# A change to a kernel

A Trainium2 kernel in raw Bass. Each change is traced through the code before it is run; then its result is given, and at the end why.

## The inputs

From the reference program:

~~~python
kernel_name = 'mk_gnn_preln_d4_gnn_r8_8dee88'
~~~

The reference program's inputs, by name, type and shape:

~~~text
x: float32 [12500, 128]
src: int32 [200000]
dst: int32 [200000]
edge_attr_128: float32 [200000, 128]
edge_weight: float32 [200000]
L0_gnn_u: float32 [1, 16]
L0_gnn_W1: float32 [272, 1024]
L0_gnn_b1: float32 [1024]
L0_gnn_W2: float32 [1024, 128]
L0_gnn_b2: float32 [128]
L1_gnn_w: float32 [128, 128]
L1_gnn_w_r: float32 [128, 128]
L1_gnn_att_w: float32 [384]
L1_gnn_loop_w: float32 [128, 128]
L2_gnn_W_src: float32 [128, 128]
L2_gnn_b_src: float32 [128]
L2_gnn_W_dst: float32 [128, 128]
L2_gnn_b_dst: float32 [128]
L3_gnn_batch_ptr: int32 [9]
L3_gnn_W_rel: float32 [128, 128]
L3_gnn_b_rel: float32 [128]
L3_gnn_W_root: float32 [128, 128]
L3_gnn_gamma: float32 [128]
L3_gnn_beta: float32 [128]
~~~

## The kernel

This version passes the check below. Parts that the changes do not touch are left out, as marked.

~~~python
import concourse.bass as bass
from concourse import mybir
from contextlib import ExitStack
F32 = mybir.dt.float32
I32 = mybir.dt.int32
U32 = mybir.dt.uint32
BF16 = mybir.dt.bfloat16
ALU = mybir.AluOpType
ACT = mybir.ActivationFunctionType
AX = mybir.AxisListType.X
D = 128
BE = 512
# ... lines 13 to 15 left out
CT = 13
CE = CT * 128
# ... lines 18 to 20 left out
def gnn(nc, x, src, dst, ea, ew, u, W1, b1, W2, b2, w, w_r, att, loop_w, Ws, bs, Wd, bd_,
        Wrel, brel, Wroot, gamma, beta, out):
    NN, NE = x.shape[0], src.shape[0]
    NBF = (NE - 4 * TP) // BE
    NR = NBF + 1
    NW = (NN + 127) // 128
# ... lines 27 to 33 left out
    NCK = (NE + CE - 1) // CE
# ... lines 35 to 37 left out
    NPC = 4 * NCK
    NITQ = (((NE + 3 * NCK * NW) // 4 + 127 * NW + 127) // 128 + UN - 1) // UN
    NBQ = NITQ * UN
    assert CE + 3 * 98 <= 4 * BE and NCK <= 128 and NITQ <= 128 and NBP >= 24 and NITQ >= 3
    def dram(name, shape, dt=F32):
        return nc.dram_tensor(name, shape, dt, kind="Internal").ap()
# ... lines 44 to 57 left out
    NC = max(NN + 132, 12632)
    AREA = sb("AREA", [128, 3 * NC])
# ... lines 60 to 65 left out
    GS = sb("GS", [128, UN, 4, TW])
    XR = sb("XR", [128, max(UN * BE, 4 * NPC, 5 * NBQ, 2 * NR * 4)])
    RNG = sb("RNG", [128, max(2 * NR, 8 * NCK, 2 * NBQ) + 2], I32)
    ID = sb("ID", [128, 128])
    IDB = sb("IDB", [128, 128], BF16)
    ONE = sb("ONE", [128, 128])
    ONB = sb("ONB", [128, 128], BF16)
    IO = sb("IO", [128, 128])
    IOB = sb("IOB", [128, 128], BF16)
# ... lines 75 to 78 left out
    GF = GS[:].rearrange("p s r f -> p (s r f)")
    PS = top.enter_context(nc.psum_tensor("PS", [128, 8, 512], F32))
# ... lines 81 to 84 left out
    class Phase:
# ... lines 86 to 90 left out
        def sem(self, name):
            if name not in self.s:
                nsem[0] += 1
                self.s[name] = nc.alloc_semaphore(name=f"{name}_{nsem[0]}")
            return self.s[name]
        def on(self, eng):
            def add(f):
                self.q[eng].append(f)
                return f
            return add
        def tile(self, shape, dt=F32, name="w"):
            self.nt += 1
            nsem[0] += 1
            return self.ctx.enter_context(nc.sbuf_tensor(f"{name}{nsem[0]}", shape, dt))
        def run(self):
# ... lines 106 to 114 left out
            nc.clear_and_free_semaphores(list(self.s.values()))
            nc.all_engine_barrier()
    def chain(e, sem):
        n = [0]
        def link(ins):
            n[0] += 1
            ins.then_inc(sem, 1)
            e.wait_ge(sem, n[0])
        return link
# ... lines 124 to 127 left out
    def p_const():
# ... lines 129 to 132 left out
        def _(e):
            link = chain(e, z)
            e.iota(IO[:], [[1, 128]], base=0, channel_multiplier=0, allow_small_or_imprecise_dtypes=True)
            e.iota(IP[:], [[0, 1]], base=0, channel_multiplier=1, allow_small_or_imprecise_dtypes=True)
            e.memset(ONE[:], 1.0)
            link(e.memset(ID[:], 0.0))
            link(e.affine_select(out=ID[:], in_=ID[:], compare_op=ALU.not_equal, fill=1.0, base=0,
                                 pattern=[[-1, 128]], channel_multiplier=1))
        @p.on("sync")
        def _(e):
            e.wait_ge(zr, 1)
            k = 0
            for t in (t2d, t3d, t4d):
                for o in range(NN, NX, 128):
                    m = min(128, NX - o)
                    e.dma_start(t[o:o + m, :], ZT[0:m, :]).then_inc(zr, 16)
                    k += 1
            e.wait_ge(zr, 1 + 16 * k)
        @p.on("vector")
        def _(e):
            e.memset(ZT[:], 0.0).then_inc(zr, 1)
            e.memset(DIN[:], 0.0)
            e.memset(DOUT[:], 0.0)
            e.memset(RNG[:], 0)
            e.wait_ge(z, 2)
            e.tensor_copy(IDB[:], ID[:])
            e.tensor_copy(ONB[:], ONE[:])
            e.tensor_copy(IOB[:], IO[:]).then_inc(c, 1)
            e.wait_ge(c, 1)
        p.run()
    def turn_rows(p, ready, pairs):
        tr, cp = p.sem("tr"), p.sem("cp")
        jobs = [(f, t, ci, r) for f, t in pairs for ci in range(NCH) for r in range(4)]
        @p.on("tensor")
        def _(e):
            e.wait_ge(*ready)
            for k, (f, t, ci, r) in enumerate(jobs):
                n = chunks[ci][1]
                if k >= 8:
                    e.wait_ge(cp, k - 7)
                v = f[0:n, ci, :].rearrange("b (p r) -> b r p", r=4)[:, r, :]
                e.transpose(PS[:, k % 8, 0:n], v, ID[0:n, 0:n]).then_inc(tr, 1)
        @p.on("vector")
        def _(e):
            for k, (f, t, ci, r) in enumerate(jobs):
                c0, n = chunks[ci]
                e.wait_ge(tr, k + 1)
                o = t.rearrange("p (b r) -> p b r", r=4)[:, c0:c0 + n, r]
                e.tensor_copy(o, PS[:, k % 8, 0:n]).then_inc(cp, 1)
            e.wait_ge(cp, len(jobs))
    def load_list(p, keys, full):
# ... lines 184 to 188 left out
        ld, st, dv, rs = (p.sem(n) for n in ("ld", "st", "dv", "rs"))
        nld = [0]
        @p.on("sync")
        def _(e):
            def put(o, i):
                e.dma_start(o, i).then_inc(ld, 16)
# ... lines 195 to 205 left out
        def _(e):
            e.wait_ge(ld, 16 * nld[0])
# ... lines 208 to 223 left out
        def _(e):
            e.wait_ge(dv, 3)
            for ci, (c0, n) in enumerate(chunks):
                e.dma_start(rngd[c0:c0 + n, :], rg[0:n, ci, :]).then_inc(st, 16)
            e.wait_ge(st, 16 * NCH)
            e.dma_start(RNG[0:1, 0:2 * NR], rngd.rearrange("(o r) t -> o (r t)", o=1)).then_inc(rs, 16)
            e.wait_ge(rs, 16)
        turn_rows(p, (dv, 3), [(fl[2], keys)] + [(fl[i], t) for i, t in full])
    B0 = AREA[:, NC:2 * NC]
    _o = [0]
    def take(n, dt=F32):
        v = B0[:, _o[0]:_o[0] + n]
        _o[0] += n
        return v if dt == F32 else v.bitcast(dt)
    MP = take(5 * NPC)
    SI = take(NPC, I32)
    V3 = take(128)
    HTS = take(1056)
# ... lines 242 to 248 stand in the diff
    YT = AREA[:, 2 * NC + 5300:3 * NC]
    assert _o[0] <= NC
    X0 = AREA[:, 0:NC]
    def p_lists():
        p = Phase()
        SF = AB[:, 0, NR * 4:NR * 8]
        load_list(p, KLD, [(1, SF)])
        @p.on("vector")
        def _(e):
            e.tensor_copy(IDX, SF).then_inc(p.sem("ix"), 1)
            e.wait_ge(p.sem("ix"), 1)
        p.run()
    def p_cells():
        p = Phase()
# ... lines 263 to 280 stand in the diff
            def put(o, i):
                e.dma_start(o, i).then_inc(ld, 16)
                nld[0] += 1
            for t, d in ((SI_, src), (DI_, dst), (EWC, ew)):
                if n > 1:
                    put(t[0:n - 1, :], d[0:(n - 1) * CE].rearrange("(c k) -> c k", k=CE))
                put(t[n - 1:n, 0:NL], d[(n - 1) * CE:NE].rearrange("(c k) -> c k", c=1))
            for o in range(NL, CE, NL):
                m = min(NL, CE - o)
                put(DI_[n - 1:n, o:o + m], dst[(n - 1) * CE:(n - 1) * CE + m].rearrange("(c k) -> c k", c=1))
            if NL < CE:
                e.wait_ge(pz, 2)
                put(SI_[n - 1:n, NL:CE], PADI[:, 0:CE - NL])
# ... lines 294 to 300 stand in the diff
            e.wait_ge(st, 32)
        @p.on("gpsimd")
# ... lines 303 to 313 stand in the diff
            for a, v in ((0, COP), (3, EWE)):
                for i in range(3):
                    if k:
                        e.wait_ge(wp, k)
                    e.tensor_copy(fv[:, :, a + i], v).then_inc(wp, 1)
                    k += 1
                    if i < 2:
                        e.wait_ge(wp, k)
                        e.tensor_tensor(v, v, fv[:, :, a + i], ALU.subtract).then_inc(wp, 1)
                        k += 1
            e.wait_ge(wp, k)
        @p.on("vector")
        def _(e):
            link = chain(e, dv)
            e.wait_ge(ld, 16 * nld[0])
            link(e.tensor_copy(DF[0:n], DI_[0:n]))
# ... lines 330 to 336 stand in the diff
            link(e.tensor_scalar(DF[0:n], DF[0:n], mn[0:n, 0:1], None, ALU.subtract))
# ... lines 338 to 366 stand in the diff
            link(e.tensor_tensor_scan(TBI[:], ONS[:], TB[:], 0.0, ALU.mult, ALU.add))
            link(e.tensor_tensor(TB[:], TBI[:], TB[:], ALU.subtract))
            link(e.scalar_tensor_tensor(out=DQ[0:n], in0=TB[0:n], scalar=128.0, in1=PRE[0:n], op0=ALU.mult, op1=ALU.add))
            link(e.tensor_tensor(DQ[0:n], DQ[0:n], LBG[0:n], ALU.subtract))
            e.tensor_copy(DD[0:n, 0:1], DQ[0:n, 0:1])
            link(e.tensor_tensor(DD[0:n, 1:98], DQ[0:n, 1:98], DQ[0:n, 0:97], ALU.subtract))
            e.nop().then_inc(mm, 1)
            e.wait_ge(mm, 4)
            e.tensor_copy(LBT[0:98, :], PS[0:98, 4, 0:n])
            e.tensor_copy(TBT[0:98], PS[0:98, 6, 0:1])
            link(e.tensor_copy(DT[0:98], PS[0:98, 5, 0:n]))
            d3 = DD3.rearrange("p (k t) -> p t k", t=3) if (3 * NCK) % 2 == 0 else DD3[:, 0:3 * NCK].rearrange("p (k t) -> p t k", t=3)
# ... lines 379 to 381 left out
            link(e.tensor_tensor(DR[1][0:98], DR[0][0:98], d3[0:98, 1, :], ALU.subtract))
            e.tensor_copy(d3[0:98, 2, :], DR[1][0:98])
            link(e.tensor_scalar(WG[0:98], IOX[0:98], TBT[0:98, 0:1], None, ALU.is_ge))
            e.nop().then_inc(mm, 1)
            e.wait_ge(mm, 6)
            for q in range(0, NBQ, 512):
                m = min(512, NBQ - q)
                i = e.tensor_scalar(IOX[:, q:q + m], PS[:, 6 + q // 512, 0:m], float(NW - 1), None, ALU.min)
            link(i)
            o = RNG[64:65, 0:2 * NBQ].rearrange("o (b t) -> o b t", t=2)
            e.tensor_scalar(o[:, :, 0], IOX[64:65, :], 128.0, None, ALU.mult)
            e.tensor_scalar(o[:, :, 1], IOX[64:65, :], 128.0, 1.0, ALU.mult, ALU.add)
# ... lines 394 to 412 stand in the diff
            e.transpose(PS[0:98, 4, 0:n], LBG[0:n], ID[0:n, 0:n])
            e.transpose(PS[0:98, 5, 0:n], DD[0:n], ID[0:n, 0:n])
            e.transpose(PS[0:98, 6, 0:128], TBI[:], ID[:]).then_inc(mm, 1)
            e.wait_ge(mm, 5)
            for q in range(0, NBQ, 512):
# ... lines 418 to 495 stand in the diff
    def p_perm():
        p = Phase()
        n = NCK
        y0 = NPC + 4
        PIH = [YT[:, y0 + 832 * i:y0 + 832 * i + 832].bitcast(BF16).rearrange("p (t k) -> p t k", k=128) for i in range(3)]
        y0 += 3 * 832
        OHG = [YT[:, y0 + 256 * i:y0 + 256 * i + 256].bitcast(BF16) for i in range(2)]
        y0 += 512
        OH6 = [YT[:, y0 + 104 * i:y0 + 104 * i + 104].bitcast(BF16).rearrange("p (t k) -> p t k", k=16) for i in range(3)]
        y0 += 312
        PAY = [YT[:, y0 + 624 * i:y0 + 624 * i + 624].bitcast(BF16).rearrange("p (t k f) -> p t k f", k=16, f=6)
               for i in range(3)]
        IOG = YT[:, y0 + 1872:y0 + 2384]
        h6, py, ph, og, mp, mg, ev, io, eg = (p.sem(k) for k in ("h6", "py", "ph", "og", "mp", "mg", "ev", "io", "eg"))
        @p.on("gpsimd")
        def _(e):
            e.iota(IOG, [[1, 512]], base=0, channel_multiplier=0, allow_small_or_imprecise_dtypes=True).then_inc(io, 1)
            fv = FLD.rearrange("p (c t f) -> p c t f", t=CT, f=6)
            for c in range(n):
                e.wait_ge(h6, c + 1)
                if c >= 3:
                    e.wait_ge(mp, c - 2)
                e.tensor_tensor(PAY[c % 3], OH6[c % 3].unsqueeze(3).to_broadcast([128, CT, 16, 6]),
                                fv[:, c, :, :].unsqueeze(2).to_broadcast([128, CT, 16, 6]), ALU.mult).then_inc(py, 1)
        @p.on("vector")
        def _(e):
            e.wait_ge(io, 1)
            lv = LP.rearrange("p (c t) -> p c t", t=CT)
            for c in range(n):
                if c >= 3:
                    e.wait_ge(py, c - 2)
                e.tensor_tensor(OH6[c % 3], IOB[:, 0:16].unsqueeze(1).to_broadcast([128, CT, 16]),
# ... lines 528 to 537 stand in the diff
            for q in range(0, n, 42):
                m = min(42, n - q)
                e.wait_ge(mg, q + m)
                e.tensor_reduce(GQR[:, 4 * q:4 * q + 4 * m], PS[:, 4 + q // 42, 0:12 * m].rearrange("p (k t) -> p k t", t=3),
                                AX, ALU.add).then_inc(eg, 1)
            e.wait_ge(eg, (n + 41) // 42)
        @p.on("tensor")
        def _(e):
            for c in range(n):
                e.wait_ge(ph, c + 1)
                e.wait_ge(py, c + 1)
                if c >= 4:
                    e.wait_ge(ev, c - 3)
# ... lines 551 to 561 left out
        def _(e):
            for c in range(n):
                e.wait_ge(mp, c + 1)
                e.activation(PRAW[:, 96 * c:96 * c + 96], PS[:, c % 4, 0:96], ACT.Copy).then_inc(ev, 1)
            e.wait_ge(ev, n)
        p.run()
    def p_post():
# ... lines 569 to 581 left out
        GL, PRI, VM, GF_, T1, T2 = (XR[:, NPC * i:NPC * i + NPC] for i in range(6))
        GI, TI, TJ = (GF[:, NPC * i:NPC * i + NPC].bitcast(I32) for i in range(3))
        g, dv, st, tp, cp, pf, ac = (p.sem(k) for k in ("g", "dv", "st", "tp", "cp", "pf", "ac"))
        mv = MP.rearrange("p (b t) -> p b t", t=5)
        @p.on("gpsimd")
        def _(e):
            v = PF.rearrange("p (b t) -> p b t", t=5)
            e.memset(v[:, :, 0:4], 255.0).then_inc(pf, 1)
            e.memset(v[:, :, 4], 0.0).then_inc(pf, 1)
            e.iota(GL, [[0, NCK], [128, 4]], base=0, channel_multiplier=1, allow_small_or_imprecise_dtypes=True)
            e.iota(PRI, [[128, NPC]], base=0, channel_multiplier=1, allow_small_or_imprecise_dtypes=True).then_inc(g, 1)
        @p.on("sync")
        def _(e):
            e.wait_ge(pf, 2)
            e.dma_start(keyd[0:128 * NBQ, :].rearrange("(p b) t -> p (b t)", p=128), PF).then_inc(st, 16)
            e.wait_ge(dv, 4)
            e.dma_start(kpd, KF).then_inc(st, 16)
            e.wait_ge(ac, 1)
            e.dma_start(ewpd, EWS).then_inc(st, 16)
            e.wait_ge(dv, 13)
            e.dma_start(gqd, GI).then_inc(st, 16)
            e.wait_ge(cp, 32)
            for i in range(2):
                e.dma_start(rowspd[i].rearrange("(c k) -> c k", c=n), RT[i][0:n].rearrange("c j r k -> c (j r k)")).then_inc(st, 16)
            e.wait_ge(st, 96)
# ... lines 607 to 636 left out
        def _(e):
            e.wait_ge(dv, 8)
            k = 0
            for f in (LOF, HIF):
                v = f.rearrange("p (c j r) -> p j r c", j=4, r=4)
                for j in range(4):
                    for r_ in range(4):
                        if k >= 8:
                            e.wait_ge(cp, k - 7)
                        e.transpose(PS[0:n, k % 8, 0:128], v[:, j, r_, :], ID[:]).then_inc(tp, 1)
                        k += 1
        @p.on("scalar")
        def _(e):
            e.wait_ge(dv, 1)
            e.activation(EWS, S2[:, :, 1], ACT.Copy).then_inc(ac, 1)
            k = 0
            for i in range(2):
                for j in range(4):
                    for r_ in range(4):
                        e.wait_ge(tp, k + 1)
                        e.activation(RT[i][0:n, j, r_, :], PS[0:n, k % 8, 0:128], ACT.Copy).then_inc(cp, 1)
                        k += 1
            e.wait_ge(cp, 32)
# ... lines 660 to 678 left out
    def edge_pass(p, nb, tail, width, part, keys, feats, ready, rstep, ACC, weight=None, count=False, srel=False):
        acc, mmd, oh, bd, dv, kx = (p.sem(n) for n in ("acc", "mmd", "oh", "bd", "dv", "kx"))
# ... lines 681 to 684 left out
        if srel:
            SF = [p.tile([128, 4]) for _ in range(2)]
            JK = [p.tile([128, 4, 128]) for _ in range(2)]
# ... lines 688 to 698 left out
        def _(e):
# ... lines 700 to 705 left out
            nu, na, nk, wp = (reg(e, x_) for x_ in ("nu", "na", "nk", "wp"))
# ... lines 707 to 733 left out
            def step(b, s, it, last):
                lo, hi = get(b, s, it, last)
                kl = keys[:, bass.ds(b * 4, 4)]
                with e.If(lo + width < hi):
                    e.wait_ge(kx, e.snap(nk))
                    linked(e.tensor_scalar(KX[:], kl, float(width), None, ALU.subtract))
                    with e.Fori(lo + width, hi, width) as wv:
                        e.wait_ge(kx, e.snap(nk))
                        sel(e, s, KX[:], b).then_inc(oh, 1)
# ... lines 743 to 746 left out
                sel(e, s, kl, b).then_inc(oh, 1)
# ... lines 748 to 764 left out
        def _(e):
            e.wait_ge(dv, 1)
# ... lines 767 to 772 left out
            def unit(s, m):
                k = e.snap(ku)
                e.wait_ge(oh, k)
# ... lines 776 to 796 left out
        if count:
            @p.on("scalar")
            def _(e):
                e.activation(R[0:1, :], ONE[0:1, 0:1].to_broadcast([1, NC]), ACT.Copy, scale=0.0).then_inc(rz, 1)
# ... lines 801 to 806 left out
                def again(s):
                    k = e.snap(kb)
                    e.wait_ge(oh, k)
                    e.wait_ge(mmd, k)
                    e.activation(SELB[:], SEL[s % 2][:], ACT.Copy).then_inc(ohb, 1)
                    e.reg_add(kb, kb, 1)
                def step(b, s, it, last):
# ... lines 814 to 819 left out
                    if srel:
                        e.wait_ge(sr, b + 1)
                        e.activation(SREL[:, bass.ds(b * 4, 4)], SF[s % 2][:], ACT.Copy).then_inc(sk, 1)
# ... lines 823 to 866 left out
        def _(e):
            for b in range(nb):
                s = b % UN
                if b >= UN:
                    e.wait_ge(bd, b - UN + 2)
                e.indirect_dma_start(GF[:, 512 * s:512 * s + 512], None, buf,
                                     bass.IndirectOffsetOnAxis(ap=idx[:, b:b + 1].bitcast(U32), axis=0)
                                     ).then_inc(ready[s], 16)
            for s in range(UN):
                e.wait_ge(ready[s], 16 * ((nb - 1 - s) // UN + 1))
        return ready
    def p_l0():
# ... lines 879 to 883 left out
        def _(e):
            for b in range(NBP):
                if b >= 12:
                    e.wait_ge(sc[b % 12], 16 * (b // 12))
                e.indirect_dma_start(keyd, bass.IndirectOffsetOnAxis(ap=SI[:, b:b + 1].bitcast(U32), axis=0),
                                     MP[:, 5 * b:5 * b + 5], None).then_inc(sc[b % 12], 16)
            for i in range(12):
                e.wait_ge(sc[i], 16 * ((NBP - 1 - i) // 12 + 1))
# ... lines 892 to 898 left out
    class Norm:
        def __init__(self, p, tag):
            self.p, self.t = p, tag
            self.st = [p.tile([128, 4, 6]) for _ in range(2)]
# ... lines 903 to 938 left out
    def l0_nodes(p):
# ... lines 940 to 958 left out
        t0, c0, ph, hd, py, pb = (p.sem(k) for k in ("t0", "c0", "ph", "hd", "py", "pb"))
# ... lines 960 to 1001 left out
        def _(e):
# ... lines 1003 to 1016 left out
            def mlp(g):
# ... lines 1018 to 1031 left out
                e.matmul(PS[0:n, 2, :], ONE[0:1, 0:n], B2[:].unsqueeze(1).to_broadcast([1, 4, D]), start=True, stop=False,
                         skip_group_check=True)
# ... lines 1034 to 1153 left out
    def p_flag():
# ... lines 1155 to 1157 left out
        def _(e):
            e.memset(R[32:33, :], M0).then_inc(p.sem("mi"), 1)
            e.memset(R[64:65, :], 0.0).then_inc(p.sem("mi"), 1)
            e.wait_ge(p.sem("mi"), 2)
# ... lines 1162 to 1177 left out
        ld, pr = p.sem("ld"), p.sem("pr")
        @p.on("sync")
        def _(e):
            e.dma_start(sdf.rearrange("(o f) -> o f", o=1), R[0:1, :]).then_inc(ld, 16)
            e.wait_ge(ld, 16)
            e.dma_start(T[:], sdf.rearrange("(p f) -> p f", p=8)).then_inc(ld, 16)
            e.wait_ge(pr, 1)
            for i in range(3):
                e.dma_start(sdd[i].rearrange("(p f) -> p f", p=8), Q[i][:]).then_inc(ld, 16)
            e.wait_ge(ld, 80)
        p.run()
    def p_l1():
# ... lines 1190 to 1305 left out
        def need(e, sem, b, back=0, more=0):
# ... lines 1307 to 1534 left out
        def _(e):
            for t, d in zip(raw, specs):
                e.dma_start(t[:], d).then_inc(wl, 16)
            for t, d in zip(rw, rows):
                e.dma_start(t[:], d.rearrange("(o f) -> o f", o=1)).then_inc(wl, 16)
        n = len(specs) + len(rows)
        @p.on("tensor")
        def _(e):
            e.wait_ge(wl, 16 * n)
            for k, t in enumerate(raw):
                if k:
                    e.wait_ge(wc, k)
                e.transpose(PS[:, 7, 0:128], t[:], ID[:]).then_inc(wt, 1)
            for k, t in enumerate(rw):
                e.wait_ge(wc, len(raw) + k)
                e.matmul(PS[:, 7, 0:128], ONE[0:1, :], t[:], start=True, stop=True).then_inc(wt, 1)
        @p.on("vector")
        def _(e):
            for k, t in enumerate(done + rep):
                e.wait_ge(wt, k + 1)
                e.tensor_copy(t[:], PS[:, 7, 0:128]).then_inc(wc, 1)
        return raw, done, rw, rep, wc, n
    def nodes(p, xin, hin, xout, turned, mm, evac, combine, finish, souts, ready, norm="act"):
        xl, gl = [p.sem(f"xl{i}") for i in range(3)], [p.sem(f"gl{i}") for i in range(3)]
        tp_, tc, pmm, ev, cb, fi = (p.sem(k) for k in ("tp", "tc", "pmm", "ev", "cb", "fi"))
        nr = Norm(p, "q")
        st = [[p.sem(f"st{a}_{i}") for i in range(3)] for a in range(len(souts) + 1)]
# ... lines 1562 to 1681 left out
    def p_l1_nodes():
        p = Phase()
        raw, wt_, _, _, wc, nw = weights(p, [w, w_r])
# ... lines 1685 to 1691 left out
        ll, wp, wq, dv, rin, rdn = (p.sem(k) for k in ("ll", "wp", "wq", "dv", "rin", "rdn"))
        cc, mkd = p.sem("cc"), p.sem("mkd")
        cn = [0]
# ... lines 1695 to 1708 left out
        def _(e):
            e.wait_ge(ll, 16)
            e.wait_ge(wc, nw)
            e.matmul(PS[:, 7, 0:128], raw[0][:], LW[:], start=True, stop=True).then_inc(wp, 1)
        @p.on("scalar")
        def _(e):
            e.wait_ge(rin, 1)
            e.activation(TMP[:], TMP[:], ACT.Sqrt).then_inc(rdn, 1)
# ... lines 1717 to 1733 left out
        def mm(e, g, n):
# ... lines 1735 to 1775 left out
    def p_keys():
# ... lines 1777 to 1779 left out
        ld, dv, tp, cp, st = (p.sem(k) for k in ("ld", "dv", "tp", "cp", "st"))
# ... lines 1781 to 1783 left out
        def _(e):
            e.dma_start(QA, keyd[0:128 * NBQ, :].rearrange("(p b) t -> p (b t)", p=128)).then_inc(ld, 16)
            e.dma_start(KP, kpd).then_inc(ld, 16)
            e.dma_start(GQ, gqd).then_inc(ld, 16)
            e.wait_ge(cp, 4 * UN)
            e.dma_start(rowsqd.rearrange("(i s) k -> i (s k)", s=UN), RT.rearrange("i s r k -> i (s r k)")).then_inc(st, 16)
            e.wait_ge(st, 16)
            e.wait_ge(ld, 48)
        @p.on("vector")
        def _(e):
            e.wait_ge(ld, 48)
            e.tensor_copy(KQ.rearrange("p (b r) -> p b r", r=4), qv[:, :, 0:4])
            e.tensor_copy(GP, qv[:, :, 4]).then_inc(dv, 1)
        @p.on("tensor")
        def _(e):
            e.wait_ge(dv, 1)
            for k in range(4 * UN):
                if k >= 8:
                    e.wait_ge(cp, k - 7)
                e.transpose(PS[0:NITQ, k % 8, 0:128], kv[:, k // 4, k % 4, :], ID[:]).then_inc(tp, 1)
        @p.on("scalar")
        def _(e):
            for k in range(4 * UN):
                e.wait_ge(tp, k + 1)
                e.activation(RT[:, k // 4, k % 4, :], PS[0:NITQ, k % 8, 0:128], ACT.Copy).then_inc(cp, 1)
            e.wait_ge(cp, 4 * UN)
# ... lines 1810 to 1819 left out
    def past(e, sem, b, back, each=1):
# ... lines 1821 to 1823 left out
    def produce_q(table):
# ... lines 1825 to 1837 left out
        ra, rb, kb, oh, gm, ev = (p.sem(k) for k in ("ra", "rb", "kb", "oh", "gm", "ev"))
        st = [p.sem(f"st{s}") for s in range(UN)]
# ... lines 1840 to 1922 left out
    UP = 8
    def produce_p(table):
# ... lines 1925 to 1939 left out
        tb, kb, oh, gm, ev, k2, fl, pq = (p.sem(k) for k in ("tb", "kb", "oh", "gm", "ev", "k2", "fl", "pq"))
        un, bg, gl, gr_, gs, pc = (p.sem(k) for k in ("un", "bg", "gl", "gr", "gs", "pc"))
        st = [p.sem(f"st{s}") for s in range(UP)]
# ... lines 1943 to 1972 left out
        def _(e):
# ... lines 1974 to 1993 left out
            with e.Else():
                def unit(b, wv, n):
                    e.wait_ge(un, n)
                    e.dma_start(TS[0], table[bass.ds(wv, 128), :]).then_inc(gl, 16)
                    e.dma_start(RW[0][:, 0, :], bv[:, bass.ds(b, 1), :].rearrange("d b k -> d (b k)")).then_inc(gr_, 16)
                def after(b, n):
                    e.wait_ge(un, n)
                    e.dma_start(pv[bass.ds(b, 1)].rearrange("b p k -> (b p) k"), OUT[0]).then_inc(gs, 16)
                e.nop().then_inc(gs, 16)
                units(e, unit, None, after)
                e.wait_ge(gs, 16 * NBP + 16)
        @p.on("gpsimd")
        def _(e):
# ... lines 2007 to 2021 left out
            with e.Else():
                def unit(b, wv, n):
                    e.wait_ge(gl, n * 16)
# ... lines 2025 to 2028 left out
        def _(e):
            f = flag(e)
            with e.If(f <= 128):
                def step(b, s, it):
                    e.wait_ge(gm, b + 1)
                    past(e, st[s], it, 1, 16)
                    e.activation(OUT[s], PS[:, 2 + s % 2, :], ACT.Copy).then_inc(ev, 1)
# ... lines 2036 to 2039 left out
        def _(e):
            sv = RNG[32:33, 0:8 * NCK].rearrange("o (c t) -> o c t", t=8)
            e.tensor_tensor(SP_[32:33, :], sv[:, :, 1], sv[:, :, 0], ALU.subtract).then_inc(fl, 1)
# ... lines 2043 to 2045 left out
            e.tensor_reduce(FL[0:1, 0:1], SP_[32:33, :], AX, ALU.max).then_inc(fl, 1)
# ... lines 2047 to 2051 left out
            with e.If(f <= 128):
                def step(b, s, it):
                    e.wait_ge(kb, b + 1)
                    past(e, gm, b, 2)
                    e.tensor_scalar(OHT[s % 2], PS[:, s % 2, :], IP[:, 0:1], None, ALU.is_equal).then_inc(oh, 1)
                peeled(e, NBP, UP, step)
            with e.Else():
                e.nop().then_inc(un, 1)
                def first(b):
                    e.wait_ge(gs, b * 16 + 16)
# ... lines 2062 to 2065 left out
                def unit(b, wv, n):
                    e.wait_ge(kb, n)
                    e.wait_ge(pq, n + b)
                    e.tensor_scalar(OHT[0], PS[:, 0, :], PC[:, 0:1], None, ALU.is_equal).then_inc(oh, 1)
                    e.wait_ge(oh, n)
# ... lines 2071 to 2076 left out
        def _(e):
# ... lines 2078 to 2085 left out
            with e.If(f <= 128):
# ... lines 2087 to 2090 left out
                def step(b, s, it):
# ... lines 2092 to 2096 left out
                    e.wait_ge(oh, b + 1)
# ... lines 2098 to 2102 left out
            with e.Else():
                def unit(b, wv, n):
                    e.wait_ge(gr_, n * 16)
                    e.matmul(PS[:, 0, :], K2, RW[0][:, 0, :], start=True, stop=True).then_inc(kb, 1)
                    e.wait_ge(oh, n)
# ... lines 2108 to 2116 left out
            def _(e):
                for g in range(NG - 1):
                    e.dma_start(flat(HK[g], grows[g]), rowsl(h2d, g)).then_inc(p.sem("hk"), 16)
                if NG > 1:
                    e.wait_ge(p.sem("hk"), 16 * (NG - 1))
        if weight is not None:
            @p.on("sync")
            def _(e):
                e.dma_start(weight, ewpd).then_inc(p.sem("wl"), 16)
            @p.on("vector")
            def _(e):
                e.wait_ge(p.sem("wl"), 16)
# ... lines 2129 to 2133 left out
            def _(e):
                e.wait_ge(p.sem("edone"), 1)
        p.run()
    def p_l2f():
# ... lines 2138 to 2142 left out
    def p_out_degrees():
# ... lines 2144 to 2146 left out
        mm, dg, rt, dv, sc, ro = (p.sem(k) for k in ("mm", "dg", "rt", "dv", "sc", "ro"))
        ld, st, sa = p.sem("ld"), p.sem("st"), p.sem("sa")
        HB = HK + [GF[:, 0:512].rearrange("p (j f) -> p j f", j=4)]
        @p.on("tensor")
        def _(e):
            for g in range(NG):
                n = grows[g]
                for j in range(4):
                    i = e.matmul(PS[0:n, 6, 4 * g + j:4 * g + j + 1], jp(R[0:1, :], g)[:, j, :], ONE[0:1, 0:1],
                                 start=True, stop=True)
            i.then_inc(mm, 1)
        @p.on("scalar")
        def _(e):
# ... lines 2160 to 2162 left out
            for g in range(1, NG, 3):
                e.wait_ge(ld, 16)
# ... lines 2165 to 2169 left out
        def _(e):
            e.dma_start(flat(HB[NG - 1], grows[NG - 1]), rowsl(h2d, NG - 1)).then_inc(ld, 16)
            a, b = 0, 0
            for g in range(NG):
# ... lines 2174 to 2179 left out
                e.dma_start(rowsl(t3d, g), flat(HB[g], grows[g])).then_inc(st, 16)
            e.wait_ge(st, 16 * NG)
        @p.on("vector")
        def _(e):
            link = chain(e, dv)
            n, c = grows[NG - 1], 4 * (NG - 1)
            e.wait_ge(mm, 1)
# ... lines 2187 to 2195 left out
            e.wait_ge(ld, 16)
# ... lines 2197 to 2205 left out
    def p_l2_nodes():
        p = Phase()
        raw, mats, _, rep, wc, nw = weights(p, [Ws, Wd], [bs, bd_])
        Q, P2S, TY = p.tile([128, 4, D]), p.tile([128, 4, D]), p.tile([1, 1])
        dv, cc = p.sem("dv"), p.sem("cc")
        @p.on("vector")
        def _(e):
            link = chain(e, dv)
            e.wait_ge(wc, nw)
            e.tensor_scalar(mats[0][:], mats[0][:], 0.5, None, ALU.mult)
            e.tensor_scalar(mats[1][:], mats[1][:], 0.5, None, ALU.mult)
            link(e.tensor_tensor(rep[0][:], rep[0][:], rep[1][:], ALU.add))
            link(e.tensor_scalar(rep[0][:], rep[0][:], 0.5, None, ALU.mult))
        def mm(e, g, n):
# ... lines 2220 to 2228 left out
        def combine(e, g, n):
# ... lines 2230 to 2235 left out
            e.tensor_tensor(Q[0:n], Q[0:n], rep[0][0:n].unsqueeze(1).to_broadcast([n, 4, D]), ALU.add).then_inc(cc, 1)
# ... lines 2237 to 2240 left out
        nodes(p, x2d, None, x3d, False, mm, evac, combine, finish, [(t4d, HO, p.sem("q5"))], (dv, 2))
# ... lines 2242 to 2245 left out
    def p_l3_nodes():
# ... lines 2247 to 2249 left out
        dv, ff = p.sem("dv"), p.sem("ff")
        @p.on("vector")
        def _(e):
            link = chain(e, dv)
            e.wait_ge(wc, nw)
            link(e.tensor_scalar(RC[:], DIN[:], 1.0, None, ALU.max))
            e.tensor_tensor(mats[1][:], mats[1][:], ID[:], ALU.add)
            link(e.reciprocal(RC[:], RC[:]))
        def mm(e, g, n):
# ... lines 2259 to 2274 left out
        def finish(e, g, n, nr):
            s = g % 2
            Y = SC[s][0:n]
            for j in range(4):
                i = e.tensor_scalar(Y[:, j, :], Y[:, j, :], nr.rs[s][0:n, j:j + 1], nr.nm[s][0:n, j:j + 1],
                                    ALU.mult, ALU.add)
            i.then_inc(nr.f, 1)
            e.wait_ge(nr.f, g + 1)
            e.tensor_tensor(Y, Y, rep[1][0:n].unsqueeze(1).to_broadcast([n, 4, D]), ALU.mult).then_inc(ff, 1)
            e.wait_ge(ff, 2 * g + 1)
            e.tensor_tensor(Y, Y, rep[2][0:n].unsqueeze(1).to_broadcast([n, 4, D]), ALU.add).then_inc(ff, 1)
            e.wait_ge(ff, 2 * g + 2)
            return e.scalar_tensor_tensor(out=TO[s][0:n], in0=Y, scalar=0.0, in1=XT3[g % 3][0:n],
# ... lines 2288 to 2294 stand in the diff
        "L0_gnn_b2", "L1_gnn_w", "L1_gnn_w_r", "L1_gnn_att_w", "L1_gnn_loop_w", "L2_gnn_W_src", "L2_gnn_b_src",
        "L2_gnn_W_dst", "L2_gnn_b_dst", "L3_gnn_W_rel", "L3_gnn_b_rel", "L3_gnn_W_root", "L3_gnn_gamma",
        "L3_gnn_beta"]
def kernel(**inputs):
    import numpy as _np
    import concourse.bacc as _bacc
    from concourse import mybir as _mybir
    from concourse.bass_utils import run_bass_kernel_spmd as _run
    nc = _bacc.Bacc("TRN2", target_bir_lowering=False, num_devices=1, dynamic_dma_scratch_size=8192)
    arrays, args = {}, []
    for name in _INS:
        a = _np.ascontiguousarray(inputs[name])
# ... lines 2307 to 2313 left out
~~~

## The check

Each version is built for the chip and then run in the instruction-level simulator with its race detector on. The run must end, and the outputs must be finite and agree with the reference within bounds. A version can fail by a data race, a semaphore race, a deadlock, NaN or inf, wrong values, a read of memory that it has not written, or a refusal by the build. The simulator fills memory that was never written with NaN and refuses most reads of bytes that still belong to an earlier tile.

## Change 1, to the kernel above

~~~diff
--- before.py
+++ after.py
@@ -242,7 +242,7 @@
     H1S = take(512)
     LISTEND = _o[0]
     AWP, COP, EWE, WP, LP = (take(NCK * CT) for _ in range(5))
-    LB4, LBT = AREA[:, 2 * NC + 5000:2 * NC + 5098], AREA[:, 2 * NC + 5100:2 * NC + 5100 + NCK]
+    LBT = AREA[:, 2 * NC + 5100:2 * NC + 5100 + NCK]
     DD3 = AREA[:, 2 * NC:2 * NC + (3 * NCK + 1) // 2].bitcast(BF16)
     LOWB = AREA[:, 2 * NC + 200:2 * NC + 264].bitcast(BF16)
     FLD = AREA[:, 2 * NC + 264:2 * NC + 264 + 3 * NCK * CT].bitcast(BF16)
@@ -263,18 +263,11 @@
         n = NCK
         S, DI, AWC, COC, EWC, DF, CSF = (X0[:, CE * i:CE * i + CE] for i in range(7))
         SI_, DI_ = S.bitcast(I32), DI.bitcast(I32)
-        AWB = YT[:, 0:CE // 2].bitcast(BF16)
-        JK = [YT[:, CE // 2 * (i + 1):CE // 2 * (i + 2)].bitcast(BF16) for i in range(4)]
         PADI, PADZ = (AREA[0:1, 2 * NC + 264 + CE * i:2 * NC + 264 + CE * (i + 1)] for i in range(2))
         PADI = PADI.bitcast(I32)
-        LOWF, IOX = p.tile([128, 128]), p.tile([128, NBQ])
-        CNT, NGR, LBI, LBG, TB, TBI, PRE, DQ, DD, ONS = (p.tile([128, 98]) for _ in range(10))
-        CTI, DT, WG = p.tile([128, 98], I32), p.tile([128, NCK]), p.tile([128, NBQ], BF16)
-        DR, TBT = [p.tile([128, NCK]) for _ in range(2)], p.tile([128, 1])
         mn, mx, rg = p.tile([128, 1]), p.tile([128, 1]), p.tile([128, 8], I32)
         wr, at3 = p.tile([128, 128]), p.tile([128, 1])
-        ld, lw, pz, g, dv, cn, mm, tp, cp, st, wp = (p.sem(k) for k in (
-            "ld", "lw", "pz", "g", "dv", "cn", "mm", "tp", "cp", "st", "wp"))
+        ld, lw, pz, dv, mm, tp, cp, st, wp = (p.sem(k) for k in ("ld", "lw", "pz", "dv", "mm", "tp", "cp", "st", "wp"))
         nld = [0]
         @p.on("sync")
         def _(e):
@@ -294,7 +287,7 @@
                 put(EWC[n - 1:n, NL:CE], PADZ[:, 0:CE - NL])
             e.dma_start(wr[:], w_r).then_inc(lw, 16)
             e.dma_start(at3[:], att[2 * D:3 * D].rearrange("(p o) -> p o", o=1)).then_inc(lw, 16)
-            e.wait_ge(dv, 11)
+            e.wait_ge(dv, 9)
             e.dma_start(rngp, rg[0:n, :]).then_inc(st, 16)
             e.wait_ge(st, 16)
             e.dma_start(RNG[32:33, 0:8 * n], rngp.rearrange("(o c) t -> o (c t)", o=1)).then_inc(st, 16)
@@ -303,11 +296,6 @@
         def _(e):
             e.memset(PADI, 127 * 128).then_inc(pz, 1)
             e.memset(PADZ, 0.0).then_inc(pz, 1)
-            e.memset(LOWF[:], 1.0).then_inc(g, 1)
-            e.wait_ge(g, 1)
-            e.affine_select(out=LOWF[:], in_=LOWF[:], compare_op=ALU.is_gt, fill=0.0, base=0,
-                            pattern=[[1, 128]], channel_multiplier=-1).then_inc(g, 1)
-            e.iota(IOX[:], [[1, NBQ]], base=0, channel_multiplier=0, allow_small_or_imprecise_dtypes=True).then_inc(g, 1)
             e.wait_ge(cp, 3 * CT)
             k = 0
             fv = FLD.rearrange("p (k t) -> p k t", t=6)
@@ -330,7 +318,6 @@
             link(e.tensor_scalar(DI_[0:n], SI_[0:n], 127, None, ALU.bitwise_and))
             link(e.tensor_scalar(SI_[0:n], SI_[0:n], 7, None, ALU.arith_shift_right))
             e.tensor_copy(AWC[0:n], SI_[0:n])
-            e.tensor_copy(AWB[0:n], SI_[0:n])
             e.tensor_copy(CSF[0:n], DI_[0:n])
             e.tensor_reduce(mn[0:n], DF[0:n], AX, ALU.min)
             link(e.tensor_reduce(mx[0:n], DF[0:n], AX, ALU.max))
@@ -338,29 +325,171 @@
             link(e.scalar_tensor_tensor(out=COC[0:n], in0=DF[0:n], scalar=256.0, in1=CSF[0:n], op0=ALU.mult, op1=ALU.add))
             link(e.tensor_scalar(CSF[0:n], AWC[0:n], 127.0, None, ALU.is_lt))
             link(e.scalar_tensor_tensor(out=COC[0:n], in0=COC[0:n], scalar=1.0, in1=CSF[0:n], op0=ALU.add, op1=ALU.mult))
-            link(e.memset(CNT[:], 0.0))
             for j in range(4):
                 e.tensor_copy(rg[0:n, 2 * j:2 * j + 1], mn[0:n])
                 i = e.tensor_scalar(rg[0:n, 2 * j + 1:2 * j + 2], mx[0:n], 1.0, None, ALU.add)
             link(i)
+            e.wait_ge(mm, 1)
+            link(e.tensor_copy(V3, PS[:, 7, 0:128]))
+        @p.on("tensor")
+        def _(e):
+            e.wait_ge(dv, 8)
+            k = 0
+            for a in (AWC, COC, EWC):
+                if a is COC:
+                    e.wait_ge(dv, 9)
+                for t in range(CT):
+                    if k >= 4:
+                        e.wait_ge(cp, k - 3)
+                    e.transpose(PS[:, k % 4, 0:n], a[0:n, 128 * t:128 * t + 128], ID[0:n, 0:n]).then_inc(tp, 1)
+                    k += 1
+            e.wait_ge(lw, 32)
+            e.matmul(PS[:, 7, 0:128], at3[:, 0:1].to_broadcast([128, 128]), wr[:], start=True, stop=True).then_inc(mm, 1)
+        @p.on("scalar")
+        def _(e):
+            k = 0
+            for t_ in (AWP, COP, EWE):
+                for t in range(CT):
+                    e.wait_ge(tp, k + 1)
+                    e.activation(t_.rearrange("p (c t) -> p t c", t=CT)[:, t, :], PS[:, k % 4, 0:n], ACT.Copy).then_inc(cp, 1)
+                    k += 1
+            e.wait_ge(cp, 3 * CT)
+        p.run()
+    NGA = X0[:, 0:98 * NCK]
+    nid = dram("nid", (NCK * 98,))
+    def p_rank():
+        p = Phase()
+        n, k5 = NCK, 5
+        W = 98 * k5
+        OHA = [YT[:, 637 * i:637 * i + 637].bitcast(BF16).rearrange("p (t a) -> p t a", a=98) for i in range(2 * k5)]
+        TM = [GF[:, 1274 * i:1274 * i + 1274].rearrange("p (t a) -> p t a", a=98) for i in range(2)]
+        MSK, LBI = XR[:, 0:W], XR[:, W:2 * W]
+        SUM = [XR[:, 2 * W + W * i:3 * W + W * i] for i in range(2)]
+        CTI = XR[:, 4 * W:5 * W].bitcast(I32)
+        LOWF = p.tile([128, 128])
+        oh, tt, rk, ga, gs, sm, sl, dv, g, lb, st = (p.sem(k) for k in (
+            "oh", "tt", "rk", "ga", "gs", "sm", "sl", "dv", "g", "lb", "st"))
+        sets = [list(range(c, min(n, c + k5))) for c in range(0, n, k5)]
+        @p.on("gpsimd")
+        def _(e):
+            e.memset(MSK, 1.0).then_inc(g, 1)
+            e.memset(LOWF[:], 1.0).then_inc(g, 1)
+            e.wait_ge(g, 2)
+            e.memset(MSK.rearrange("p (c a) -> p c a", a=98)[:, :, 0], 0.0)
+            e.affine_select(out=LOWF[:], in_=LOWF[:], compare_op=ALU.is_gt, fill=0.0, base=0,
+                            pattern=[[1, 128]], channel_multiplier=-1).then_inc(g, 1)
+        @p.on("sync")
+        def _(e):
+            e.wait_ge(gs, 5 * len(sets))
+            e.dma_start(nid.rearrange("(o k) -> o k", o=1), NGA[0:1, :]).then_inc(st, 16)
+            e.wait_ge(st, 16)
+        @p.on("vector")
+        def _(e):
+            e.wait_ge(g, 3)
+            e.tensor_copy(LOWB, LOWF[:]).then_inc(lb, 1)
+            gl = chain(e, gs)
+            def hot(c):
+                if c >= 2 * k5:
+                    e.wait_ge(rk, c - 2 * k5 + 1)
+                    e.wait_ge(sm, c - 2 * k5 + 1)
+                e.tensor_tensor(OHA[c % (2 * k5)], IOB[:, 0:98].unsqueeze(1).to_broadcast([128, CT, 98]),
+                                AWP[:, CT * c:CT * c + CT].unsqueeze(2).to_broadcast([128, CT, 98]), ALU.is_equal
+                                ).then_inc(oh, 1)
+            def pick(c, q):
+                if c >= 2:
+                    e.wait_ge(sl, c - 1)
+                v = SUM[q % 2][:, 98 * (c % k5):98 * (c % k5) + 98]
+                e.tensor_tensor(TM[c % 2], OHA[c % (2 * k5)], v.unsqueeze(1).to_broadcast([128, CT, 98]), ALU.mult
+                                ).then_inc(sm, 1)
+                e.wait_ge(sm, c + 1)
+                e.tensor_reduce(LP[:, CT * c:CT * c + CT], TM[c % 2], AX, ALU.add).then_inc(sl, 1)
+            def begins(q):
+                m = 98 * len(sets[q])
+                ng = NGA[:, W * q:W * q + m]
+                e.wait_ge(tt, sets[q][-1] + 1)
+                gl(e.tensor_scalar(CTI[:, 0:m], PS[:, q % 2, 0:m], 3.0, None, ALU.add))
+                gl(e.tensor_scalar(CTI[:, 0:m], CTI[:, 0:m], 2, None, ALU.arith_shift_right))
+                gl(e.tensor_copy(ng, CTI[:, 0:m]))
+                gl(e.tensor_tensor_scan(LBI[:, 0:m], MSK[:, 0:m], ng, 0.0, ALU.mult, ALU.add))
+                gl(e.tensor_tensor(LBI[:, 0:m], LBI[:, 0:m], ng, ALU.subtract))
+                e.wait_ge(rk, sets[q][-1] + 1)
+                if q >= 2:
+                    e.wait_ge(sm, sets[q - 2][-1] + 1)
+                e.scalar_tensor_tensor(out=SUM[q % 2][:, 0:m], in0=LBI[:, 0:m], scalar=4.0, in1=PS[:, 2 + q % 2, 0:m],
+                                       op0=ALU.mult, op1=ALU.add).then_inc(ga, 1)
+                e.wait_ge(ga, q + 1)
+            for c in sets[0]:
+                hot(c)
+            for q in range(len(sets)):
+                if q + 1 < len(sets):
+                    for c in sets[q + 1]:
+                        hot(c)
+                begins(q)
+                for c in sets[q]:
+                    pick(c, q)
+            e.wait_ge(sl, n)
+            link = chain(e, dv)
+            k = NCK * CT
+            av, wv = AWP.rearrange("p (c t) -> p c t", t=CT), WP.rearrange("p (c t) -> p c t", t=CT)
+            link(e.memset(WP, 0.0))
+            for d in range(1, CT):
+                q = X0[:, (d % 2) * k:(d % 2 + 1) * k].rearrange("p (c t) -> p c t", t=CT)[:, :, d:CT]
+                link(e.tensor_tensor(q, av[:, :, d:CT], av[:, :, 0:CT - d], ALU.is_equal))
+                link(e.tensor_tensor(wv[:, :, d:CT], wv[:, :, d:CT], q, ALU.add))
+            PO, T1 = X0[:, 0:k].bitcast(I32), X0[:, k:2 * k].bitcast(I32)
+            T2 = X0[:, 2 * k:3 * k].bitcast(I32)
+            link(e.tensor_tensor(LP, LP, WP, ALU.add))
+            link(e.tensor_copy(PO, LP))
+            link(e.tensor_scalar(T1, PO, 2, 127, ALU.arith_shift_right, ALU.bitwise_and))
+            link(e.tensor_copy(WP, T1))
+            link(e.tensor_scalar(T2, PO, 9, None, ALU.arith_shift_right))
+            link(e.tensor_scalar(T2, T2, 2, None, ALU.arith_shift_left))
+            link(e.tensor_scalar(T1, PO, 3, None, ALU.bitwise_and))
+            link(e.tensor_tensor(T1, T1, T2, ALU.add))
+            link(e.tensor_copy(LP, T1))
+        @p.on("tensor")
+        def _(e):
+            e.wait_ge(lb, 1)
+            for q, s in enumerate(sets):
+                if q >= 2:
+                    e.wait_ge(ga, q - 1)
+                for c in s:
+                    o = 98 * (c % k5)
+                    e.wait_ge(oh, c + 1)
+                    for v, b, sem_ in ((ONB[:], 0, tt), (LOWB, 2, rk)):
+                        for t in range(CT):
+                            i = e.matmul(PS[:, b + q % 2, o:o + 98], v, OHA[c % (2 * k5)][:, t, :], start=(t == 0),
+                                         stop=(t == CT - 1), skip_group_check=True)
+                        i.then_inc(sem_, 1)
+        p.run()
+    def p_bases():
+        p = Phase()
+        n = NCK
+        LOWF, IOX = p.tile([128, 128]), p.tile([128, NBQ])
+        NGR, LBI, LBG, TB, TBI, PRE, DQ, DD, ONS = (p.tile([128, 98]) for _ in range(9))
+        CTI, DT, WG = p.tile([128, 98], I32), p.tile([128, NCK]), p.tile([128, NBQ], BF16)
+        DR, TBT = [p.tile([128, NCK]) for _ in range(2)], p.tile([128, 1])
+        ld, g, dv, mm = (p.sem(k) for k in ("ld", "g", "dv", "mm"))
+        @p.on("sync")
+        def _(e):
+            e.dma_start(NGR[0:n], nid.rearrange("(c a) -> c a", a=98)).then_inc(ld, 16)
+        @p.on("gpsimd")
+        def _(e):
+            e.memset(LOWF[:], 1.0).then_inc(g, 1)
+            e.wait_ge(g, 1)
+            e.affine_select(out=LOWF[:], in_=LOWF[:], compare_op=ALU.is_gt, fill=0.0, base=0,
+                            pattern=[[1, 128]], channel_multiplier=-1).then_inc(g, 1)
+            e.iota(IOX[:], [[1, NBQ]], base=0, channel_multiplier=0, allow_small_or_imprecise_dtypes=True).then_inc(g, 1)
+        @p.on("vector")
+        def _(e):
+            link = chain(e, dv)
+            e.wait_ge(ld, 16)
+            e.wait_ge(g, 3)
             link(e.memset(ONS[:], 1.0))
-            for a in range(NW):
-                if a >= 4:
-                    e.wait_ge(cn, a - 3)
-                e.tensor_scalar(JK[a % 4][0:n], AWB[0:n], float(a), None, ALU.is_equal, ALU.add,
-                                accum_out=CNT[0:n, a:a + 1]).then_inc(cn, 1)
-            e.wait_ge(cn, NW)
-            e.wait_ge(g, 3)
-            e.tensor_copy(LOWB, LOWF[:])
-            link(e.tensor_scalar(CTI[0:n], CNT[0:n], 3.0, None, ALU.add))
-            link(e.tensor_scalar(CTI[0:n], CTI[0:n], 2, None, ALU.arith_shift_right))
-            link(e.tensor_copy(NGR[0:n], CTI[0:n]))
             link(e.tensor_tensor_scan(LBI[0:n], ONS[0:n], NGR[0:n], 0.0, ALU.mult, ALU.add))
             link(e.tensor_tensor(LBG[0:n], LBI[0:n], NGR[0:n], ALU.subtract))
-            link(e.tensor_scalar(LB4[0:n], LBG[0:n], 4.0, None, ALU.mult))
             e.wait_ge(mm, 2)
             link(e.tensor_scalar(CTI[:], PS[:, 4, 0:98], 127.0, None, ALU.add))
-            e.tensor_copy(V3, PS[:, 7, 0:128])
             e.tensor_copy(PRE[0:n], PS[0:n, 5, 0:98])
             link(e.tensor_scalar(CTI[:], CTI[:], 7, None, ALU.arith_shift_right))
             link(e.tensor_copy(TB[:], CTI[:]))
@@ -394,19 +523,8 @@
             link(e.tensor_scalar(RNG[96:97, 0:NBQ], IOX[96:97, :], 384.0, None, ALU.mult))
         @p.on("tensor")
         def _(e):
-            e.wait_ge(dv, 8)
-            k = 0
-            for a in (AWC, COC, EWC):
-                if a is COC:
-                    e.wait_ge(dv, 9)
-                for t in range(CT):
-                    if k >= 4:
-                        e.wait_ge(cp, k - 3)
-                    e.transpose(PS[:, k % 4, 0:n], a[0:n, 128 * t:128 * t + 128], ID[0:n, 0:n]).then_inc(tp, 1)
-                    k += 1
-            e.wait_ge(lw, 32)
-            e.matmul(PS[:, 7, 0:128], at3[:, 0:1].to_broadcast([128, 128]), wr[:], start=True, stop=True)
-            e.wait_ge(dv, 17)
+            e.wait_ge(ld, 16)
+            e.wait_ge(g, 3)
             e.matmul(PS[:, 4, 0:98], ONE[0:n, :], NGR[0:n], start=True, stop=True).then_inc(mm, 1)
             e.matmul(PS[0:n, 5, 0:98], LOWF[0:n, 0:n], NGR[0:n], start=True, stop=True).then_inc(mm, 1)
             e.wait_ge(mm, 3)
@@ -418,78 +536,6 @@
                 m = min(512, NBQ - q)
                 i = e.matmul(PS[:, 6 + q // 512, 0:m], ONB[0:98, :], WG[0:98, q:q + m], start=True, stop=True)
             i.then_inc(mm, 1)
-        @p.on("scalar")
-        def _(e):
-            k = 0
-            for t_ in (AWP, COP, EWE):
-                for t in range(CT):
-                    e.wait_ge(tp, k + 1)
-                    e.activation(t_.rearrange("p (c t) -> p t c", t=CT)[:, t, :], PS[:, k % 4, 0:n], ACT.Copy).then_inc(cp, 1)
-                    k += 1
-            e.wait_ge(cp, 3 * CT)
-        p.run()
-    def p_rank():
-        p = Phase()
-        n = NCK
-        OHA = [YT[:, 637 * i:637 * i + 637].bitcast(BF16).rearrange("p (t a) -> p t a", a=98) for i in range(3)]
-        TM = [YT[:, 1911 + 1274 * i:3185 + 1274 * i].rearrange("p (t a) -> p t a", a=98) for i in range(2)]
-        oh, rk, sm, sl, dv = (p.sem(k) for k in ("oh", "rk", "sm", "sl", "dv"))
-        @p.on("vector")
-        def _(e):
-            def hot(c):
-                if c >= 3:
-                    e.wait_ge(rk, c - 2)
-                for t in range(CT):
-                    k = CT * c + t
-                    i = e.tensor_scalar(OHA[c % 3][:, t, :], IOB[:, 0:98], AWP[:, k:k + 1], None, ALU.is_equal)
-                i.then_inc(oh, 1)
-            def pick(c):
-                e.wait_ge(rk, c + 1)
-                if c >= 2:
-                    e.wait_ge(sl, c - 1)
-                e.tensor_tensor(TM[c % 2], OHA[c % 3], PS[:, c % 3, 0:98].unsqueeze(1).to_broadcast([128, CT, 98]),
-                                ALU.mult).then_inc(sm, 1)
-                e.wait_ge(sm, c + 1)
-                e.tensor_reduce(LP[:, CT * c:CT * c + CT], TM[c % 2], AX, ALU.add).then_inc(sl, 1)
-            hot(0)
-            if n > 1:
-                hot(1)
-            for c in range(n):
-                if c + 2 < n:
-                    hot(c + 2)
-                pick(c)
-            e.wait_ge(sl, n)
-            link = chain(e, dv)
-            k = NCK * CT
-            av, wv = AWP.rearrange("p (c t) -> p c t", t=CT), WP.rearrange("p (c t) -> p c t", t=CT)
-            link(e.memset(WP, 0.0))
-            for d in range(1, CT):
-                q = X0[:, (d % 2) * k:(d % 2 + 1) * k].rearrange("p (c t) -> p c t", t=CT)[:, :, d:CT]
-                link(e.tensor_tensor(q, av[:, :, d:CT], av[:, :, 0:CT - d], ALU.is_equal))
-                link(e.tensor_tensor(wv[:, :, d:CT], wv[:, :, d:CT], q, ALU.add))
-            PO, T1 = X0[:, 0:k].bitcast(I32), X0[:, k:2 * k].bitcast(I32)
-            T2 = X0[:, 2 * k:3 * k].bitcast(I32)
-            link(e.tensor_tensor(LP, LP, WP, ALU.add))
-            link(e.tensor_copy(PO, LP))
-            link(e.tensor_scalar(T1, PO, 2, 127, ALU.arith_shift_right, ALU.bitwise_and))
-            link(e.tensor_copy(WP, T1))
-            link(e.tensor_scalar(T2, PO, 9, None, ALU.arith_shift_right))
-            link(e.tensor_scalar(T2, T2, 2, None, ALU.arith_shift_left))
-            link(e.tensor_scalar(T1, PO, 3, None, ALU.bitwise_and))
-            link(e.tensor_tensor(T1, T1, T2, ALU.add))
-            link(e.tensor_copy(LP, T1))
-        @p.on("tensor")
-        def _(e):
-            for c in range(n):
-                if c >= 3:
-                    e.wait_ge(sm, c - 2)
-                e.matmul(PS[:, c % 3, 0:98], ID[0:n, c:c + 1].to_broadcast([n, 128]), LB4[0:n, :], start=True, stop=False,
-                         skip_group_check=True)
-                e.wait_ge(oh, c + 1)
-                for t in range(CT):
-                    i = e.matmul(PS[:, c % 3, 0:98], LOWB, OHA[c % 3][:, t, :], start=False, stop=(t == CT - 1),
-                                 skip_group_check=True)
-                i.then_inc(rk, 1)
         p.run()
     PRAW = X0[:, 0:96 * NCK]
     GQR = YT[:, 0:NPC]
@@ -528,10 +574,9 @@
                                 lv[:, c, :].unsqueeze(2).to_broadcast([128, CT, 16]), ALU.is_equal).then_inc(h6, 1)
                 if c >= 3:
                     e.wait_ge(mp, c - 2)
-                for t in range(CT):
-                    k = CT * c + t
-                    i = e.tensor_scalar(PIH[c % 3][:, t, :], IOB[:], WP[:, k:k + 1], None, ALU.is_equal)
-                i.then_inc(ph, 1)
+                e.tensor_tensor(PIH[c % 3], IOB[:].unsqueeze(1).to_broadcast([128, CT, 128]),
+                                WP[:, CT * c:CT * c + CT].unsqueeze(2).to_broadcast([128, CT, 128]), ALU.is_equal
+                                ).then_inc(ph, 1)
                 if c >= 2:
                     e.wait_ge(mg, c - 1)
                 e.tensor_scalar(OHG[c % 2][0:98, :], IOG[0:98, :], LBT[0:98, c:c + 1], None, ALU.is_ge).then_inc(og, 1)
@@ -2288,7 +2333,7 @@
                                           op0=ALU.max, op1=ALU.add)
         SC = nodes(p, x3d, t4d, None, True, mm, evac, combine, finish, [(out, TO, None)], (dv, 2), norm="dve")
         p.run()
-    for phase in (p_const, p_lists, p_cells, p_rank, p_perm, p_post, p_l0, p_flag, p_l1, p_l1_nodes, p_keys, p_l2f,
+    for phase in (p_const, p_lists, p_cells, p_rank, p_bases, p_perm, p_post, p_l0, p_flag, p_l1, p_l1_nodes, p_keys, p_l2f,
                   p_out_degrees, p_l2b, p_l2_nodes, p_l3, p_l3_nodes):
         phase()
 _INS = ["x", "src", "dst", "edge_attr_128", "edge_weight", "L0_gnn_u", "L0_gnn_W1", "L0_gnn_b1", "L0_gnn_W2",
~~~

### Trace

1. Hunks in order.
- Layout: `LB4` goes; `LBT` stays at `AREA` 2·NC+5100.
- `p_cells` set-up: drops `AWB`, `JK`, the base tiles and semaphores `g`, `cn`.
- `p_cells` sync: the wait on `dv` becomes 9.
- `p_cells` gpsimd: loses `LOWF` and `IOX`.
- `p_cells` vector: loses the `AWB` copy, the `CNT` memset and the counting loop; the `V3` copy from bank 7 moves up, behind a wait for `mm` 1. The tensor and scalar streams move up.
- New `NGA` (`X0[:, 0:98*NCK]`), DRAM tensor `nid`, and a rewritten `p_rank` on `YT`, `GF`, `XR` and banks 0 to 3.
- New `p_bases`: the remainder of the old `p_cells`, with `NGR` loaded from `nid`.
- `p_perm`: one broadcast `tensor_tensor` fills `PIH`.
- Phase list: `p_bases` follows `p_rank`.

2. `p_cells`, the `dv` count. Links: `DF` 1, `DI_` 2, `SI_` 3, `mx` 4, `DF` minus `mn` 5, `COC` 6, `CSF` 7, `COC` 8, and with the memset gone `rg` is 9, `V3` 10. Sync needs `rg`, and 9 gives it. Tensor waits 8 before the transposes and 9 before those of `COC`; both are reached without anything from tensor. `V3` waits `mm` 1, which comes from the bank 7 matmul after `lw` 32. There is no cycle, and the old wait for 17 left with its producers.

3. `p_rank` sizes. `NC` is at least 12632, so `YT` has at least 7332 floats; ten `OHA` slots take 6370. `W` is 490 and `XR` is used to 2450. `p_post` already uses `XR` to 6·`NPC`; with `NCK` near 121 that is about 2904. `TM` uses 2548 floats of `GF`; the lines that set `UN` and `TW` are left out, but `p_post`'s use of `XR` suggests `UN` of at least 6, so `GF` of at least 3072. `NGA` needs 98·`NCK`, at most 12544, inside `X0`.

4. Does PSUM accumulation survive five groups in one bank? Each `start` clears bits over the bank, but the groups run one after another on tensor, and one is finished before the next starts. The Trainium skill's PSUM page says that only the bits are cleared and the data stay. So columns 0:98, 98:196 and onward keep their sums.

5. Bank reuse and collisions. Set 0 uses banks 0 and 2, set 1 banks 1 and 3, set 2 banks 0 and 2 again after `e.wait_ge(ga, q - 1)`, that is `ga` 1. That increment comes from the `scalar_tensor_tensor` of `begins(0)`, issued after bank 0 was read through the `gl` chain, and it itself reads bank 2. `begins(q)` reads only after `tt` and then `rk` reach the last chunk of the set. No engine meets another in a bank.

6. `OHA`, `SUM` and `TM` reuse. `hot(10)` waits `rk` 1 and `sm` 1: chunk 0 ranked and multiplied. `hot(60)` waits 51 for both, chunk 50. `SUM[q % 2]` waits `sm` of set q−2. `TM[c % 2]` waits `sl` c−1. For vector, `begins(0)` needs `tt` 5, tensor needs `oh` 5, which `hot(0..4)` gave; `hot` of set 1 precedes with no waits. At set 2, `hot(10..14)` follows `pick(0..4)`. No deadlock appears; the last, possibly short set uses `m` correctly.

7. Pool start-up: the strided `MSK` memset has no increment of its own. The affine_select after it raises `g` to 3. Each Q7 core takes its instructions in order and the increment needs all eight cores, so the memset is done on every partition. Vector waits `g` 3.

8. Values: the scan with `MSK` zero at each chunk start resets the running sum; subtracting `ng` gives the exclusive base. `ONB` as stationary operand repeats the counts on all partitions, so `NGA[0:1, :]` holds counts for all chunks. Padding windows of 127 match no column and give 0. Operands are legal: `SUM` takes only one PSUM input.

9. Who reads `NGA` last? Sync does:
`e.wait_ge(gs, 5 * len(sets))`, then `e.dma_start(nid..., NGA[0:1, :]).then_inc(st, 16)`, and `e.wait_ge(st, 16)`.
The DMA reads partition 0 of `X0`, columns 0 to 98·`NCK`. `gs` is complete when the fifth link of the last `begins` is done, so earlier vector writes are ordered before the read.

10. What does vector do with `X0` after that? After the final picks it runs `e.wait_ge(sl, n)`, the `WP` memset, then for d=1 writes `q = X0[:, (d % 2) * k:(d % 2 + 1) * k]`, with k = 13·`NCK`: with `NCK` 121, columns 1573 to 3146 on all partitions, 0 included. d=2 writes 0 to 1573. Then `PO`, `T1`, `T2` write 0 to 4719. All lie under the 11858 columns the DMA reads.

11. Does anything order those writes after the DMA? `st` is named in the sync stream alone. Vector's waits in `p_rank` are `g`, `rk`, `sm`, `sl`, `tt`, `gs`, `ga` and `dv`; none is incremented by the DMA or by an instruction that waits for it. Tensor waits `lb`, `ga`, `oh`. The final pick and memset only delay vector. The Trainium skill's DMA page gives the completion semaphore as the ordering an author has. So the first `X0` write and the DMA's read are unordered, a write-after-read race. If the DMA is late, `nid` takes 0/1 flags in place of counts, but the missing order is there on every schedule.

12. `p_bases`: `ld` 16 and `g` 3 are awaited by vector and tensor before `NGR`, `LOWF` and `IOX` are used. `mm` runs 1, 2 from tensor, 3 from the vector nop, 4 from the transposes, 5 from the second vector nop, 6 from the `WG` matmuls, as before. `nid` is written before the barrier, since sync waits `st` 16. This phase closes.

13. `p_perm`: `PIH` keeps the `mp` wait before its write and the `ph` increment on the single instruction. It closes.

14. Weighing: semaphores count up, banks are guarded and no operand is illegal. The one fault is the overwrite of `NGA` in `X0` by vector while sync's DMA to `nid` may still read it. The forecast is a data race, reported on SBUF in `p_rank`; wrong bases would be only its possible result.

Verdict before the run: it fails with a data race (chance of passing: 7 in 100).

### Result

The version failed with a data race.

~~~text
RaceCondition: Single-core race (core 0)
WRITE(AREA) without proper synchronization with prior op READ(AREA) that updates st_40 to 16, but this WRITE only waited on st_40 >= 0. The prior op is SDMA packets on HWDGE queue of SP (qSPDynamicHW) engines 0 (#41 on engine 0).
Prior Instruction I-614 :  SP DMACopy wait:S[gs_34]>=125 out=[dt.float32@nid_set:[[11858, 1], [1, 11858]]] in=[dt.float32@AREA_set:[[37896, 1], [1, 11858]]] queue=qSPDynamicHW mode=Copy oob_is_err=True cce_op=AluOpType.bypass single_packet=False ant_dge_precooked=True  update:S[st_40]+=16
Current Instruction I-1828 : DVE TensorTensor wait:S[dv_37]>=1 out=[dt.float32@AREA_set+1574:[[37896, 128], [13, 121], [1, 12]]] in=[dt.float32@AREA_set+17233:[[37896, 128], [13, 121], [1, 12]], dt.float32@AREA_set+17232:[[37896, 128], [13, 121], [1, 12]]] op=AluOpType.is_equal  update:S[dv_37]++1
~~~

## Trying a fix

Steps 9 to 11 found this. I-614 is sync's read of `NGA[0:1, :]`, 11858 columns, issued at `gs` 125; I-1828 is vector's d=1 `is_equal` write at column 1574. Vector must wait for `st_40` at 16 before its first write to `X0`.

~~~diff
--- before.py
+++ after.py
@@ -433,4 +433,5 @@
             av, wv = AWP.rearrange("p (c t) -> p c t", t=CT), WP.rearrange("p (c t) -> p c t", t=CT)
             link(e.memset(WP, 0.0))
+            e.wait_ge(st, 16)
             for d in range(1, CT):
                 q = X0[:, (d % 2) * k:(d % 2 + 1) * k].rearrange("p (c t) -> p c t", t=CT)[:, :, d:CT]
~~~

The wait stands before the loop over d, so it precedes every vector write to `X0` after the counts. The DMA needs only `gs` at 125, which vector reaches in the last `begins`, so no cycle arises. The count 16 is the single DMA's full increment. The wait changes no `dv` count and takes no space. What remains is a fault in `p_bases` or `p_perm` that the race hid; their printed waits look complete. Chance of passing: 90 in 100.

The patched version passed the check.

The run confirms that one wait, placed after the `WP` memset, ends the race without a deadlock, and the check reported no fault behind it; the patched version was not run on a chip. The patch cures the fault and gives up the overlap of the DMA with the window passes. Moving that scratch off the columns of `NGA` would also mend it. The cause's "first write to `X0`" is false: `gl(e.tensor_copy(ng, CTI[:, 0:m]))` writes there earlier, before the DMA.

## Why change 1 failed

The rule is the Trainium skill's DMA page: the completion semaphore is the order an author has, so an engine that overwrites the source of a DMA issued by sync has to be ordered after it, by its own wait or through an engine that has waited.

In the passing kernel the same `X0` scratch was safe, because `p_rank` had no DMA reading `X0` and `p.run()` ends each phase in a barrier. A chip could be harmed, since a late read would send scratch values to `nid`; not run.

The trace in hindsight. Steps 9 to 11 decided it.

Step 8 misnames a value: `begins` adds 3 to each count and shifts right by 2 before the copy to `ng`, so `NGA` holds numbers of groups of four, not the counts. Step 11's "counts" has the same slip, and so has the forecast's "after the counts"; the race does not depend on it. Step 3 rests on left-out lines: "suggests `UN` of at least 6" does not follow, because `XR` may be sized by other terms of its `max`, such as `2 * NR * 4`; the room for `TM` in `GF` was thus guessed. The patched version keeps `TM` there and passes. Step 11's "0/1 flags" is incomplete: `PO`, `T1` and `T2` could be read too.

What steps 4 to 8, 12 and 13 say of order and room was tested in the simulator only.

To carry over. When a change adds a DMA issued by sync that reads a scratch region, follow every engine's later writes to that region, up to a phase barrier before which some engine has waited for the DMA, and find what orders them after the DMA, such as a wait on its completion semaphore, or on an increment that itself comes after such a wait. A wait by the issuing queue alone does not hold back another engine.
